# A change to a kernel

A Trainium2 kernel in raw Bass. Each change is traced through the code before it is run; then its result is given, and at the end why.

## The inputs

The reference program's inputs, by name, type and shape:

~~~text
dense_ctx: float32 [512, 16]
ids: int32 [512, 32]
tbl_0: float32 [1000, 64]
tbl_1: float32 [12500, 64]
tbl_2: float32 [125000, 64]
tbl_3: float32 [12500, 64]
tbl_4: float32 [1250, 64]
tbl_5: float32 [12500, 64]
tbl_6: float32 [1250, 64]
tbl_7: float32 [12500, 64]
tbl_8: float32 [1250, 64]
tbl_9: float32 [1000, 64]
tbl_10: float32 [12500, 64]
tbl_11: float32 [1000, 64]
tbl_12: float32 [12500, 64]
tbl_13: float32 [1000, 64]
tbl_14: float32 [12500, 64]
tbl_15: float32 [125000, 64]
tbl_16: float32 [12500, 64]
tbl_17: float32 [1250, 64]
tbl_18: float32 [12500, 64]
tbl_19: float32 [1000, 64]
tbl_20: float32 [1000, 64]
tbl_21: float32 [12500, 64]
tbl_22: float32 [1250, 64]
tbl_23: float32 [1250, 64]
tbl_24: float32 [12500, 64]
tbl_25: float32 [1250, 64]
tbl_26: float32 [12500, 64]
tbl_27: float32 [12500, 64]
tbl_28: float32 [12500, 64]
tbl_29: float32 [12500, 64]
tbl_30: float32 [1000, 64]
tbl_31: float32 [1250, 64]
W_top1: float32 [512, 512]
b_top1: float32 [512]
W_top2: float32 [512, 256]
b_top2: float32 [256]
W_top3: float32 [256, 1]
L0_rec_w: float32 [496, 64, 64]
~~~

## The kernel

This version passes the check below.

~~~python
from contextlib import ExitStack
import concourse.bass as bass
from concourse import mybir
F32 = mybir.dt.float32
F32R = mybir.dt.float32r
BF16 = mybir.dt.bfloat16
I32 = mybir.dt.int32
ALU = mybir.AluOpType
ACT = mybir.ActivationFunctionType
P = 128
FIELDS = 32
EMBED = 64
BATCH = 512
BT = BATCH // P
MS = FIELDS // 2
GS = FIELDS // 4
DENSE = 16
N1, N2 = 512, 256
SPLIT_RING = 3
SLOTS = 4
PRODUCT_RING = 8
GATHER_RING = 4
POOL_SPLITS_FROM = 8
SUM_LAG = 4
SPLIT_AHEAD = 2
def pair(i, j):
    return i * (FIELDS - 1) - i * (i - 1) // 2 + j - i - 1
def lane_of(i, m):
    before = sum(2 * (MS - 1 - a // 2) for a in range(i % 4, i, 4))
    return before + 2 * (m - i // 2 - 1)
def chunks_of(m):
    return (2 * m + 3) // 4
def first_chunk(m):
    return sum(chunks_of(a) for a in range(m))
def chunk_list():
    return [(m, c) for m in range(MS) for c in range(chunks_of(m))]
def schedule():
    GATHER, POOL_SPLIT, BLOCK, TRANSPOSES, LANDING = 3.1, 3.7, 2, 4, 6
    chunks = chunk_list()
    gathers = [(m, f, t) for m in range(MS) for f in range(2) for t in range(BT)]
    steps, landed = [], {}
    pool = tensor = 0
    gathered = split = taken = 0
    parts_age = None
    def gather_until(limit):
        nonlocal pool, gathered
        while gathered < len(gathers) and gathers[gathered][0] < taken + GATHER_RING and pool < limit:
            steps.append(("gather", *gathers[gathered]))
            pool += GATHER
            landed[gathers[gathered][0]] = pool + LANDING
            gathered += 1
    def split_chunk():
        nonlocal pool, split
        if split < len(chunks):
            if chunks[split][0] >= POOL_SPLITS_FROM:
                gather_until(tensor)
                pool = max(pool, tensor) + POOL_SPLIT
            steps.append(("weights", split))
            split += 1
    def take_fields(now):
        nonlocal tensor, taken, parts_age
        if taken == MS:
            return
        if now:
            gather_until(float("inf") if gathered < 8 * (taken + 1) else tensor)
            tensor = max(tensor, landed[taken])
        if parts_age is None and gathered >= 8 * (taken + 1) and tensor >= landed[taken]:
            steps.append(("parts", taken))
            parts_age = 0
        if parts_age is not None and (now or parts_age >= 3):
            steps.append(("transposes", taken))
            tensor += TRANSPOSES
            taken += 1
            parts_age = None
    steps.append(("diagonals", 0))
    for _ in range(SPLIT_AHEAD):
        split_chunk()
    for m in range(MS):
        if taken == m:
            take_fields(True)
        gather_until(tensor)
        steps.append(("diagonal", m))
        if m % 2 and m // 2 + 1 < GS:
            steps.append(("diagonals", m // 2 + 1))
        for i in range(2 * m):
            steps.append(("block", m, i))
            tensor += BLOCK
            if parts_age is not None:
                parts_age += 1
            if i % 4 == 0:
                split_chunk()
            gather_until(tensor)
            take_fields(False)
    assert taken == MS and gathered == len(gathers) and split == len(chunks)
    return steps
def dlrm_tower(nc, dense_ctx, ids, tables, W_top1, b_top1, W_top2, b_top2, W_top3, w, out):
    STEPS = schedule()
    slot_at = {}
    product_at = {}
    split_at = {}
    for s in STEPS:
        if s[0] == "transposes":
            for f in range(min(2, FIELDS - 1 - 2 * s[1])):
                slot_at["T", s[1], f] = len(slot_at)
            slot_at["E", s[1]] = len(slot_at)
        elif s[0] == "diagonal":
            slot_at["D", s[1]] = len(slot_at)
        elif s[0] == "block":
            slot_at[s[1:]] = len(slot_at)
            product_at[s[1:]] = len(product_at)
        elif s[0] in ("weights", "diagonals"):
            split_at[s] = len(split_at)
    by_slot = {n: k for k, n in slot_at.items()}
    BLOCKS = len(product_at)
    block_of = {n: k for k, n in product_at.items()}
    chunks = chunk_list()
    def loads_of(g, c):
        return sum(5 if c < a else 6 for a in range(g % 2, g + 1, 2) if c <= a)
    def by_pool(step):
        return step[0] == "weights" and chunks[step[1]][0] >= POOL_SPLITS_FROM
    low_at = {}
    for s in STEPS:
        if s in split_at:
            low_at[s] = sum(by_pool(a) == by_pool(s) for a in low_at)
    with ExitStack() as ctx:
        def sb(name, shape, dt=F32):
            return ctx.enter_context(nc.sbuf_tensor(name, shape, dt))
        def sem(name):
            return ctx.enter_context(nc.semaphore(name))
        ids_sb = sb("ids_sb", [P, BT, FIELDS], I32)
        gathered = sb("gathered", [P, GATHER_RING, BT, 2, EMBED])
        parts = sb("parts", [P, 2, BT, 2, 2, EMBED])
        e_parts = sb("e_parts", [P, FIELDS - 1, BATCH], F32R)
        e_pairs = sb("e_pairs", [P, MS, BATCH])
        raw_rows = [4 * (GS - 1), 4 * GS]
        raw = [sb(f"raw{h}", [P, raw_rows[h], 4, EMBED]) for h in range(2)]
        w_high = sb("w_high", [P, SPLIT_RING, 4, 2 * EMBED], F32R)
        w_low = sb("w_low", [P, SPLIT_RING, 4, 2 * EMBED], F32R)
        d_high = sb("d_high", [P, 2, 2, 2, EMBED], F32R)
        d_low = sb("d_low", [P, 2, 2, 2, EMBED], F32R)
        products = sb("products", [P, PRODUCT_RING, BATCH])
        d_products = sb("d_products", [P, BATCH])
        selector = sb("selector", [P, 2 * 32])
        identity = sb("identity", [P, P])
        zero_row = sb("zero_row", [1, BATCH], BF16)
        dense_sb = sb("dense_sb", [P, BT, 32])
        b1_sb = sb("b1_sb", [P, N1 // P])
        b2_sb = sb("b2_sb", [P, N2 // P])
        w3_sb = sb("w3_sb", [P, N2 // P])
        tail = raw[0][:].rearrange("p i j l -> p (i j l)")
        w1_sb = tail[:, 0:4 * N1].rearrange("p (t n) -> p t n", t=4)
        w2_sb = tail[:, 4 * N1:4 * N1 + 4 * N2].rearrange("p (t n) -> p t n", t=4)
        z_sb = tail[:, 3072:3072 + 4 * BATCH].rearrange("p (t b) -> p t b", t=4)
        h1_sb = tail[:, 5120:5120 + 4 * BATCH].rearrange("p (t b) -> p t b", t=4)
        h2_sb = e_pairs[:, 0:2, :]
        y_sb = e_pairs[0:1, 2, :]
        z_ps = ctx.enter_context(nc.psum_tensor("z_ps", [P, 4, BATCH], F32))
        slots = ctx.enter_context(nc.psum_tensor("slots", [P, SLOTS, BATCH], F32))
        ids_loaded = sem("ids_loaded")
        small_loaded = sem("small_loaded")
        w1_loaded = sem("w1_loaded")
        raw_loaded = [[sem(f"raw{h}_rows{4 * c}_loaded") for c in range(GS)] for h in range(2)]
        fields_gathered = [sem(f"fields_gathered{h}") for h in range(GATHER_RING)]
        constants_ready = sem("constants_ready")
        identity_ready = sem("identity_ready")
        dense_cleared = sem("dense_cleared")
        parts_high = sem("parts_high")
        parts_ready = sem("parts_ready")
        w_high_ready = sem("w_high_ready")
        w_low_vector = sem("w_low_vector")
        w_low_pool = sem("w_low_pool")
        slot_filled = sem("slot_filled")
        slot_copied = sem("slot_copied")
        products_ready = sem("products_ready")
        diagonals_ready = sem("diagonals_ready")
        diagonals_summed = sem("diagonals_summed")
        products_summed = sem("products_summed")
        z_copied = [sem("z_copied_act"), sem("z_copied_dve")]
        h1_filled = sem("h1_filled")
        h1_ready = [sem("h1_ready_act"), sem("h1_ready_dve")]
        h2_filled = sem("h2_filled")
        h2_ready = [sem("h2_ready_act"), sem("h2_ready_dve")]
        y_filled = sem("y_filled")
        y_ready = sem("y_ready")
        y_stored = sem("y_stored")
        def wait_split(engine, *step):
            engine.wait_ge(w_low_pool if by_pool(step) else w_low_vector, low_at[step] + 1)
        def wait_rows_split(engine, g, c):
            if c < chunks_of(2 * g + 1):
                wait_split(engine, "weights", first_chunk(2 * g + 1) + c)
            if c == g:
                wait_split(engine, "diagonals", g)
        def wait_group_split(engine, g):
            wait_rows_split(engine, g, g)
        def copies_before(n):
            return sum(by_slot[a][0] in ("T", "E") for a in range(n))
        def raw_chunk(m, c):
            g = m // 2
            rows = min(4, 2 * m - 4 * c)
            j = 2 * (m % 2)
            return raw[g % 2][:, 4 * c:4 * c + rows, j:j + 2, :], rows
        def raw_diagonals(g):
            flat = raw[g % 2][:].rearrange("p i j l -> p (i j) l")
            return flat[:, 16 * g + 1:16 * g + 12:10, :]
        W1_LOADS = 2 + MS + sum(
            1 + (lane_of(i, MS - 1) + 1) // 32 - lane_of(i, i // 2 + 1) // 32 for i in range(FIELDS - 2))
        def low_part(engine, c):
            src, rows = raw_chunk(*chunks[c])
            low, high = (x[:, c % SPLIT_RING, 0:rows, :].rearrange("p i (j l) -> p i j l", j=2)
                         for x in (w_low, w_high[:].bitcast(F32)))
            return engine.tensor_tensor(low, src, high, ALU.subtract)
        block = ctx.enter_context(nc.Block())
        @block.sync
        def _(sp):
            sp.dma_start(ids_sb[:], ids.rearrange("(t p) f -> p t f", p=P)).then_inc(ids_loaded, 16)
            def load_raw(g, c):
                for i in range(4 * c, min(4 * c + 4, 4 * g + 3)):
                    j = max(4 * g, i + 1)
                    k = 4 * g + 4 - j
                    src = w[pair(i, j):pair(i, j) + k, :, :].rearrange("p k l -> k p l")
                    for half in range(1 if c < g else 2):
                        sp.dma_start(raw[g % 2][64 * half:64 * half + 64, i, 4 - k:4, :], src
                                     ).then_inc(raw_loaded[g % 2][c], 16)
            def copy_raw(g, c):
                if c < g:
                    sp.wait_ge(raw_loaded[g % 2][c], 16 * (loads_of(g, c) - 1))
                    sp.dma_start(raw[g % 2][64:128, 4 * c:4 * c + 4, :, :],
                                 raw[g % 2][0:64, 4 * c:4 * c + 4, :, :]).then_inc(raw_loaded[g % 2][c], 16)
            before = None
            for g in range(GS):
                for c in range(g + 1):
                    if g >= 2 and c < g - 1:
                        wait_rows_split(sp, g - 2, c)
                    load_raw(g, c)
                    if before:
                        copy_raw(*before)
                    before = g, c
            wait_group_split(sp, GS - 2)
            sp.dma_start(w2_sb, W_top2.rearrange("(t p) n -> p t n", p=P)).then_inc(w1_loaded, 16)
            n = 1
            for i in range(FIELDS - 2):
                lane, row, left = lane_of(i, i // 2 + 1), pair(i, 2 * (i // 2 + 1)), 2 * (MS - 1 - i // 2)
                while left:
                    t, r = lane // 32, lane % 32
                    k = min(left, 32 - r)
                    at = 32 * (i % 4) + r
                    sp.dma_start(w1_sb[at:at + k, t, :], W_top1[row:row + k, :]).then_inc(w1_loaded, 16)
                    lane, row, left, n = lane + k, row + k, left - k, n + 1
            for m in range(MS):
                row = pair(2 * m, 2 * m + 1)
                sp.dma_start(w1_sb[80 + m:81 + m, 3, :], W_top1[row:row + 1, :]).then_inc(w1_loaded, 16)
            sp.dma_start(w1_sb[112:128, 3, :], W_top1[N1 - DENSE:N1, :]).then_inc(w1_loaded, 16)
            assert n + MS + 1 == W1_LOADS
            sp.wait_ge(y_ready, 1)
            sp.dma_start(out.rearrange("b o -> o b"), y_sb).then_inc(y_stored, 16)
            sp.wait_ge(y_stored, 16)
        @block.gpsimd
        def _(pool):
            pool.wait_ge(constants_ready, 3)
            pool.affine_select(out=identity[:], in_=identity[:], compare_op=ALU.not_equal, fill=1.0,
                               base=0, pattern=[[-1, P]], channel_multiplier=1).then_inc(identity_ready, 1)
            pool.wait_ge(ids_loaded, 16)
            for s in STEPS:
                if s[0] == "gather":
                    m, f, t = s[1:]
                    if m >= GATHER_RING and f == t == 0:
                        pool.wait_ge(slot_filled, slot_at["E", m - GATHER_RING] + 1)
                    pool.indirect_dma_start(
                        out=gathered[:, m % GATHER_RING, t, f, :], out_offset=None,
                        in_=tables[2 * m + f],
                        in_offset=bass.IndirectOffsetOnAxis(
                            ap=ids_sb[:, t, 2 * m + f:2 * m + f + 1], axis=0),
                    ).then_inc(fields_gathered[m % GATHER_RING], 16)
                elif by_pool(s):
                    c = s[1]
                    pool.wait_ge(w_high_ready, split_at[s] + 1)
                    low_part(nc.gpsimd, c).then_inc(w_low_pool, 1)
        @block.scalar
        def _(act):
            act.wait_ge(dense_cleared, 1)
            act.dma_start(dense_sb[:, :, 16:32], dense_ctx.rearrange("(t p) d -> p t d", p=P)
                          ).then_inc(small_loaded, 16)
            act.dma_start(b1_sb[:], b_top1.rearrange("(t p) -> p t", p=P),
                          allow_slow_non_contiguous=True).then_inc(small_loaded, 16)
            act.dma_start(b2_sb[:], b_top2.rearrange("(t p) -> p t", p=P),
                          allow_slow_non_contiguous=True).then_inc(small_loaded, 16)
            act.dma_start(w3_sb[:], W_top3.rearrange("(t p) o -> p (t o)", p=P),
                          allow_slow_non_contiguous=True).then_inc(small_loaded, 16)
            for s in STEPS:
                if s[0] == "parts":
                    m = s[1]
                    act.wait_ge(fields_gathered[m % GATHER_RING], 16 * 2 * BT * (m // GATHER_RING + 1))
                    if m >= 2:
                        act.wait_ge(slot_filled, slot_at["E", m - 2])
                    nc.scalar.activation(
                        parts[:, m % 2, :, :, 0, :].bitcast(F32R).rearrange("p t f k -> p (t f) k"),
                        gathered[:, m % GATHER_RING, :, :, :].rearrange("p t f k -> p (t f) k"),
                        ACT.Copy).then_inc(parts_high, 1)
                elif s[0] == "transposes":
                    m = s[1]
                    for f in range(min(2, FIELDS - 1 - 2 * m)):
                        n = slot_at["T", m, f]
                        act.wait_ge(slot_filled, n + 1)
                        nc.scalar.activation(e_parts[:, 2 * m + f, :], slots[:, n % SLOTS, :],
                                             ACT.Copy).then_inc(slot_copied, 1)
                    n = slot_at["E", m]
                    act.wait_ge(slot_filled, n + 1)
                    nc.scalar.activation(e_pairs[:, m, :], slots[:, n % SLOTS, :],
                                         ACT.Copy).then_inc(slot_copied, 1)
                elif s[0] == "weights":
                    c, (m, at) = s[1], chunks[s[1]]
                    act.wait_ge(raw_loaded[m // 2 % 2][at], 16 * loads_of(m // 2, at))
                    if c >= SPLIT_RING:
                        pm, pc = chunks[c - SPLIT_RING]
                        act.wait_ge(slot_filled, slot_at[pm, min(4 * pc + 3, 2 * pm - 1)] + 1)
                    src, rows = raw_chunk(m, at)
                    nc.scalar.activation(
                        w_high[:, c % SPLIT_RING, 0:rows, :].rearrange("p i (j l) -> p i j l", j=2), src,
                        ACT.Copy).then_inc(w_high_ready, 1)
                elif s[0] == "diagonals":
                    g = s[1]
                    act.wait_ge(raw_loaded[g % 2][g], 16 * loads_of(g, g))
                    if g >= 2:
                        act.wait_ge(slot_filled, slot_at["D", 2 * g - 3] + 1)
                    src = raw_diagonals(g).unsqueeze(2).broadcast_to((P, 2, 2, EMBED))
                    nc.scalar.activation(d_high[:, g % 2, :, :, :], src, ACT.Copy).then_inc(w_high_ready, 1)
            act.wait_ge(products_summed, BLOCKS)
            wait_group_split(act, GS - 2)
            for t in (0, 2):
                nc.scalar.activation(z_sb[:, t, :], z_ps[:, t, :], ACT.Copy).then_inc(z_copied[0], 1)
            act.wait_ge(small_loaded, 64)
            for t in (0, 2):
                act.wait_ge(h1_filled, t + 1)
                nc.scalar.activation(h1_sb[:, t, :], slots[:, t, :], ACT.Relu,
                                     bias=b1_sb[:, t:t + 1]).then_inc(h1_ready[0], 1)
            act.wait_ge(h2_filled, 1)
            nc.scalar.activation(h2_sb[:, 0, :], z_ps[:, 0, :], ACT.Relu,
                                 bias=b2_sb[:, 0:1]).then_inc(h2_ready[0], 1)
            act.wait_ge(y_filled, 1)
            nc.scalar.activation(y_sb, z_ps[0:1, 2, :], ACT.Copy).then_inc(y_ready, 1)
        @block.vector
        def _(dve):
            nc.vector.memset(dense_sb[:], 0.0).then_inc(dense_cleared, 1)
            nc.vector.memset(selector[:], 0.0).then_inc(constants_ready, 1)
            nc.vector.memset(zero_row[:], 0.0).then_inc(constants_ready, 1)
            nc.vector.memset(identity[:], 0.0).then_inc(constants_ready, 1)
            dve.wait_ge(constants_ready, 3)
            nc.vector.memset(selector[0:64, 31:32], 1.0).then_inc(constants_ready, 1)
            nc.vector.memset(selector[64:128, 32:33], 1.0).then_inc(constants_ready, 1)
            for s in STEPS:
                if s[0] == "parts":
                    m = s[1]
                    dve.wait_ge(parts_high, m + 1)
                    nc.vector.tensor_tensor(
                        parts[:, m % 2, :, :, 1, :].rearrange("p t f k -> p (t f) k"),
                        gathered[:, m % GATHER_RING, :, :, :].rearrange("p t f k -> p (t f) k"),
                        parts[:, m % 2, :, :, 0, :].rearrange("p t f k -> p (t f) k"),
                        ALU.subtract).then_inc(parts_ready, 1)
                elif s[0] == "weights" and not by_pool(s):
                    dve.wait_ge(w_high_ready, split_at[s] + 1)
                    low_part(nc.vector, s[1]).then_inc(w_low_vector, 1)
                elif s[0] == "diagonals":
                    g = s[1]
                    dve.wait_ge(w_high_ready, split_at[s] + 1)
                    src = raw_diagonals(g).unsqueeze(2).broadcast_to((P, 2, 2, EMBED))
                    nc.vector.tensor_tensor(d_low[:, g % 2, :, :, :], src,
                                            d_high[:, g % 2, :, :, :].bitcast(F32),
                                            ALU.subtract).then_inc(w_low_vector, 1)
                elif s[0] == "diagonal":
                    m = s[1]
                    n = slot_at["D", m]
                    dve.wait_ge(slot_copied, copies_before(slot_at["E", m] + 1))
                    if m % 2 == 0 and m:
                        dve.wait_ge(diagonals_summed, m // 2)
                    dve.wait_ge(slot_filled, n + 1)
                    half = 64 * (m % 2)
                    nc.vector.tensor_tensor(
                        d_products[half:half + 64, :], slots[64:128, n % SLOTS, :], e_pairs[64:128, m, :],
                        ALU.mult).then_inc(diagonals_ready, 1)
                elif s[0] == "block":
                    m, i = s[1:]
                    n, q = slot_at[m, i], product_at[m, i]
                    if q >= PRODUCT_RING:
                        dve.wait_ge(products_summed, q - PRODUCT_RING + 1)
                    dve.wait_ge(slot_filled, n + 1)
                    nc.vector.tensor_tensor(
                        products[:, q % PRODUCT_RING, :], slots[:, n % SLOTS, :], e_pairs[:, m, :],
                        ALU.mult).then_inc(products_ready, 1)
            dve.wait_ge(products_summed, BLOCKS)
            for t in (1, 3):
                nc.vector.tensor_copy(z_sb[:, t, :], z_ps[:, t, :]).then_inc(z_copied[1], 1)
            dve.wait_ge(small_loaded, 64)
            for t in (1, 3):
                dve.wait_ge(h1_filled, t + 1)
                nc.vector.tensor_scalar(h1_sb[:, t, :], slots[:, t, :], b1_sb[:, t:t + 1], 0.0,
                                        ALU.add, ALU.max).then_inc(h1_ready[1], 1)
            dve.wait_ge(h2_filled, 2)
            nc.vector.tensor_scalar(h2_sb[:, 1, :], z_ps[:, 1, :], b2_sb[:, 1:2], 0.0,
                                    ALU.add, ALU.max).then_inc(h2_ready[1], 1)
        @block.tensor
        def _(pe):
            pe.wait_ge(constants_ready, 5)
            for t in range(4):
                for q in range(4):
                    nc.tensor.matmul(z_ps[32 * q:32 * q + 32, t, :], zero_row[:, 0:32], zero_row[:],
                                     start=True, stop=False, skip_group_check=True)
            pe.wait_ge(identity_ready, 1)
            pe.wait_ge(small_loaded, 64)
            for t in range(BT):
                nc.tensor.matmul(z_ps[96:128, 3, P * t:P * t + P], dense_sb[:, t, :], identity[:],
                                 start=False, stop=False, skip_group_check=True)
            def free_slot(n):
                if n >= SLOTS:
                    before = by_slot[n - SLOTS]
                    if before[0] in ("T", "E"):
                        pe.wait_ge(slot_copied, copies_before(n - SLOTS + 1))
                    elif before[0] == "D":
                        pe.wait_ge(diagonals_ready, before[1] + 1)
                    else:
                        pe.wait_ge(products_ready, product_at[before] + 1)
            def sum_blocks(first, count):
                pe.wait_ge(products_ready, first + count)
                for q in range(first, first + count):
                    m, i = block_of[q]
                    lane, quadrant = lane_of(i, m), i % 4
                    t, r = lane // 32, lane % 32
                    last = nc.tensor.matmul(z_ps[32 * quadrant:32 * quadrant + 32, t, :],
                                            selector[:, 31 - r:63 - r], products[:, q % PRODUCT_RING, :],
                                            start=False, stop=m == MS - 1, skip_group_check=True)
                last.then_inc(products_summed, count)
            def sum_diagonals(g):
                pe.wait_ge(diagonals_ready, 2 * g + 2)
                r = DENSE + 2 * g
                nc.tensor.matmul(z_ps[64:96, 3, :], selector[:, 31 - r:63 - r], d_products[:], start=False,
                                 stop=g == GS - 1, skip_group_check=True).then_inc(diagonals_summed, 1)
            summed = d_summed = 0
            for s in STEPS:
                if s[0] == "transposes":
                    m = s[1]
                    pe.wait_ge(parts_ready, m + 1)
                    for f in range(min(2, FIELDS - 1 - 2 * m)):
                        n = slot_at["T", m, f]
                        free_slot(n)
                        for t in range(BT):
                            last = nc.tensor.transpose(
                                slots[:, n % SLOTS, P * t:P * t + P],
                                parts[:, m % 2, t, f, :, :].rearrange("p h k -> p (h k)"), identity[:])
                        last.then_inc(slot_filled, 1)
                    n = slot_at["E", m]
                    free_slot(n)
                    for t in range(BT):
                        last = nc.tensor.transpose(
                            slots[:, n % SLOTS, P * t:P * t + P],
                            gathered[:, m % GATHER_RING, t, :, :].rearrange("p f k -> p (f k)"), identity[:])
                    last.then_inc(slot_filled, 1)
                elif s[0] == "diagonal":
                    m = s[1]
                    n = slot_at["D", m]
                    if m % 2 == 0 and d_summed < m // 2:
                        sum_diagonals(d_summed)
                        d_summed += 1
                    pe.wait_ge(slot_copied, copies_before(slot_at["T", m, 0] + 1))
                    wait_split(pe, "diagonals", m // 2)
                    free_slot(n)
                    for part, weights in enumerate((d_high, d_low)):
                        last = nc.tensor.matmul(
                            slots[:, n % SLOTS, :],
                            weights[:, m // 2 % 2, m % 2, :, :].rearrange("p c l -> p (c l)"),
                            e_parts[:, 2 * m, :], start=part == 0, stop=part == 1)
                    last.then_inc(slot_filled, 1)
                elif s[0] == "block":
                    m, i = s[1:]
                    n, q = slot_at[m, i], product_at[m, i]
                    c = first_chunk(m) + i // 4
                    if i % 4 == 0:
                        wait_split(pe, "weights", c)
                    if i >= 2 * m - 2:
                        pe.wait_ge(slot_copied, copies_before(slot_at["T", i // 2, i % 2] + 1))
                    free_slot(n)
                    for part, weights in enumerate((w_high, w_low)):
                        last = nc.tensor.matmul(slots[:, n % SLOTS, :], weights[:, c % SPLIT_RING, i % 4, :],
                                                e_parts[:, i, :], start=part == 0, stop=part == 1)
                    last.then_inc(slot_filled, 1)
                    if q + 1 - summed >= SUM_LAG + 4:
                        sum_blocks(summed, 4)
                        summed += 4
                        if m % 2 and i >= 6 and d_summed == m // 2:
                            sum_diagonals(d_summed)
                            d_summed += 1
            if d_summed < GS:
                sum_diagonals(d_summed)
            while summed < BLOCKS:
                sum_blocks(summed, 4)
                summed += 4
            pe.wait_ge(w1_loaded, 16 * W1_LOADS)
            pe.wait_ge(z_copied[0], 1)
            for n in range(N1 // P):
                for k in range(4):
                    if n == 0 and k:
                        pe.wait_ge(z_copied[k % 2], k // 2 + 1)
                    last = nc.tensor.matmul(slots[:, n, :], w1_sb[:, k, P * n:P * n + P],
                                            z_sb[:, k, :], start=k == 0, stop=k == 3)
                last.then_inc(h1_filled, 1)
            for n in range(N2 // P):
                for k in range(4):
                    if n == 0:
                        pe.wait_ge(h1_ready[k % 2], k // 2 + 1)
                    last = nc.tensor.matmul(z_ps[:, n, :], w2_sb[:, k, P * n:P * n + P],
                                            h1_sb[:, k, :], start=k == 0, stop=k == 3)
                last.then_inc(h2_filled, 1)
            for k in range(N2 // P):
                pe.wait_ge(h2_ready[k % 2], 1)
                last = nc.tensor.matmul(z_ps[0:1, 2, :], w3_sb[:, k:k + 1], h2_sb[:, k, :],
                                        start=k == 0, stop=k == 1)
            last.then_inc(y_filled, 1)
def kernel(**inputs):
    import numpy as np
    import concourse.bacc as bacc
    from concourse.bass_utils import run_bass_kernel_spmd
    nc = bacc.Bacc("TRN2", target_bir_lowering=False, num_devices=1)
    arrays, aps = {}, {}
    for name, value in inputs.items():
        a = np.ascontiguousarray(value)
        arrays[f"in_{name}"] = a
        aps[name] = nc.dram_tensor(f"in_{name}", a.shape, mybir.dt.from_np(a.dtype),
                                   kind="ExternalInput").ap()
    out = nc.dram_tensor("out_y", (BATCH, 1), F32, kind="ExternalOutput").ap()
    dlrm_tower(nc, aps["dense_ctx"], aps["ids"], [aps[f"tbl_{f}"] for f in range(FIELDS)],
               aps["W_top1"], aps["b_top1"], aps["W_top2"], aps["b_top2"], aps["W_top3"],
               aps["L0_rec_w"], out)
    r = run_bass_kernel_spmd(nc, [arrays], core_ids=[0])
    return r.results[0]["out_y"]
~~~

## The check

Each version is built for the chip and then run in the instruction-level simulator with its race detector on. The run must end, and the outputs must be finite and agree with the reference within bounds. A version can fail by a data race, a semaphore race, a deadlock, NaN or inf, wrong values, a read of memory that it has not written, or a refusal by the build. The simulator fills memory that was never written with NaN and refuses most reads of bytes that still belong to an earlier tile. The race detector takes semaphore waits and drains, with what follows from them, as order. Queue order serves between TensorE's matmuls and transposes, except in the row-tile case below; on another engine it does not order a compute instruction's write after an earlier compute instruction's read, whatever the distance. It also counts as data races, when nothing orders them, two engines on one PSUM bank and 32-partition quadrant, reads included; two matmuls from different row tiles of one tiling mode into one bank and quadrant; and two Pool instructions in which different Q7 cores both read or both write the same 16 partitions, the cores being counted from each operand's start partition. A wait on an engine's compute instruction covers its earlier compute instructions. Most reads of SBUF or PSUM bytes last written under another tensor's name are refused, padding included.

## Change 1, to the kernel above

~~~diff
--- before.py
+++ after.py
@@ -22,6 +22,7 @@
 GATHER_RING = 4
 POOL_SPLITS_FROM = 8
 SUM_LAG = 4
+LOWS_AFTER = 2
 SPLIT_AHEAD = 2
 def pair(i, j):
     return i * (FIELDS - 1) - i * (i - 1) // 2 + j - i - 1
@@ -35,13 +36,13 @@
 def chunk_list():
     return [(m, c) for m in range(MS) for c in range(chunks_of(m))]
 def schedule():
-    GATHER, POOL_SPLIT, BLOCK, TRANSPOSES, LANDING = 3.1, 3.7, 2, 4, 6
+    GATHER, POOL_SPLIT, BLOCK, TRANSPOSES, LANDING = 3.1, 3.7, 2, 1.5, 6
     chunks = chunk_list()
     gathers = [(m, f, t) for m in range(MS) for f in range(2) for t in range(BT)]
     steps, landed = [], {}
     pool = tensor = 0
     gathered = split = taken = 0
-    parts_age = None
+    lows_due = None
     def gather_until(limit):
         nonlocal pool, gathered
         while gathered < len(gathers) and gathers[gathered][0] < taken + GATHER_RING and pool < limit:
@@ -57,27 +58,27 @@
                 pool = max(pool, tensor) + POOL_SPLIT
             steps.append(("weights", split))
             split += 1
-    def take_fields(now):
-        nonlocal tensor, taken, parts_age
-        if taken == MS:
-            return
-        if now:
-            gather_until(float("inf") if gathered < 8 * (taken + 1) else tensor)
-            tensor = max(tensor, landed[taken])
-        if parts_age is None and gathered >= 8 * (taken + 1) and tensor >= landed[taken]:
-            steps.append(("parts", taken))
-            parts_age = 0
-        if parts_age is not None and (now or parts_age >= 3):
-            steps.append(("transposes", taken))
-            tensor += TRANSPOSES
-            taken += 1
-            parts_age = None
+    def take_fields():
+        nonlocal tensor, taken, lows_due
+        steps.append(("fields", taken))
+        tensor += TRANSPOSES
+        taken += 1
+        lows_due = LOWS_AFTER
+    def make_lows():
+        nonlocal lows_due
+        if lows_due is not None:
+            steps.append(("lows", taken - 1))
+            lows_due = None
     steps.append(("diagonals", 0))
     for _ in range(SPLIT_AHEAD):
         split_chunk()
     for m in range(MS):
         if taken == m:
-            take_fields(True)
+            gather_until(float("inf") if gathered < 8 * (m + 1) else tensor)
+            tensor = max(tensor, landed[m])
+            take_fields()
+        if taken == m + 1:
+            make_lows()
         gather_until(tensor)
         steps.append(("diagonal", m))
         if m % 2 and m // 2 + 1 < GS:
@@ -85,12 +86,17 @@
         for i in range(2 * m):
             steps.append(("block", m, i))
             tensor += BLOCK
-            if parts_age is not None:
-                parts_age += 1
+            if lows_due is not None:
+                lows_due -= 1
+                if lows_due <= 0:
+                    make_lows()
             if i % 4 == 0:
                 split_chunk()
             gather_until(tensor)
-            take_fields(False)
+            if (lows_due is None and taken < MS and gathered >= 8 * (taken + 1)
+                    and tensor >= landed[taken]):
+                take_fields()
+    make_lows()
     assert taken == MS and gathered == len(gathers) and split == len(chunks)
     return steps
 def dlrm_tower(nc, dense_ctx, ids, tables, W_top1, b_top1, W_top2, b_top2, W_top3, w, out):
@@ -99,9 +105,7 @@
     product_at = {}
     split_at = {}
     for s in STEPS:
-        if s[0] == "transposes":
-            for f in range(min(2, FIELDS - 1 - 2 * s[1])):
-                slot_at["T", s[1], f] = len(slot_at)
+        if s[0] == "fields":
             slot_at["E", s[1]] = len(slot_at)
         elif s[0] == "diagonal":
             slot_at["D", s[1]] = len(slot_at)
@@ -129,8 +133,7 @@
             return ctx.enter_context(nc.semaphore(name))
         ids_sb = sb("ids_sb", [P, BT, FIELDS], I32)
         gathered = sb("gathered", [P, GATHER_RING, BT, 2, EMBED])
-        parts = sb("parts", [P, 2, BT, 2, 2, EMBED])
-        e_parts = sb("e_parts", [P, FIELDS - 1, BATCH], F32R)
+        e_parts = sb("e_parts", [P, FIELDS, BATCH], F32R)
         e_pairs = sb("e_pairs", [P, MS, BATCH])
         raw_rows = [4 * (GS - 1), 4 * GS]
         raw = [sb(f"raw{h}", [P, raw_rows[h], 4, EMBED]) for h in range(2)]
@@ -164,13 +167,13 @@
         constants_ready = sem("constants_ready")
         identity_ready = sem("identity_ready")
         dense_cleared = sem("dense_cleared")
-        parts_high = sem("parts_high")
-        parts_ready = sem("parts_ready")
+        fields_high = sem("fields_high")
+        fields_copied = sem("fields_copied")
+        fields_low = sem("fields_low")
         w_high_ready = sem("w_high_ready")
         w_low_vector = sem("w_low_vector")
         w_low_pool = sem("w_low_pool")
         slot_filled = sem("slot_filled")
-        slot_copied = sem("slot_copied")
         products_ready = sem("products_ready")
         diagonals_ready = sem("diagonals_ready")
         diagonals_summed = sem("diagonals_summed")
@@ -192,8 +195,6 @@
                 wait_split(engine, "diagonals", g)
         def wait_group_split(engine, g):
             wait_rows_split(engine, g, g)
-        def copies_before(n):
-            return sum(by_slot[a][0] in ("T", "E") for a in range(n))
         def raw_chunk(m, c):
             g = m // 2
             rows = min(4, 2 * m - 4 * c)
@@ -287,26 +288,15 @@
             act.dma_start(w3_sb[:], W_top3.rearrange("(t p) o -> p (t o)", p=P),
                           allow_slow_non_contiguous=True).then_inc(small_loaded, 16)
             for s in STEPS:
-                if s[0] == "parts":
+                if s[0] == "fields":
                     m = s[1]
-                    act.wait_ge(fields_gathered[m % GATHER_RING], 16 * 2 * BT * (m // GATHER_RING + 1))
-                    if m >= 2:
-                        act.wait_ge(slot_filled, slot_at["E", m - 2])
-                    nc.scalar.activation(
-                        parts[:, m % 2, :, :, 0, :].bitcast(F32R).rearrange("p t f k -> p (t f) k"),
-                        gathered[:, m % GATHER_RING, :, :, :].rearrange("p t f k -> p (t f) k"),
-                        ACT.Copy).then_inc(parts_high, 1)
-                elif s[0] == "transposes":
-                    m = s[1]
-                    for f in range(min(2, FIELDS - 1 - 2 * m)):
-                        n = slot_at["T", m, f]
-                        act.wait_ge(slot_filled, n + 1)
-                        nc.scalar.activation(e_parts[:, 2 * m + f, :], slots[:, n % SLOTS, :],
-                                             ACT.Copy).then_inc(slot_copied, 1)
                     n = slot_at["E", m]
                     act.wait_ge(slot_filled, n + 1)
+                    nc.scalar.activation(e_parts[0:64, 2 * m, :], slots[0:64, n % SLOTS, :], ACT.Copy)
+                    nc.scalar.activation(e_parts[64:128, 2 * m + 1, :], slots[64:128, n % SLOTS, :],
+                                         ACT.Copy).then_inc(fields_high, 1)
                     nc.scalar.activation(e_pairs[:, m, :], slots[:, n % SLOTS, :],
-                                         ACT.Copy).then_inc(slot_copied, 1)
+                                         ACT.Copy).then_inc(fields_copied, 1)
                 elif s[0] == "weights":
                     c, (m, at) = s[1], chunks[s[1]]
                     act.wait_ge(raw_loaded[m // 2 % 2][at], 16 * loads_of(m // 2, at))
@@ -348,14 +338,16 @@
             nc.vector.memset(selector[0:64, 31:32], 1.0).then_inc(constants_ready, 1)
             nc.vector.memset(selector[64:128, 32:33], 1.0).then_inc(constants_ready, 1)
             for s in STEPS:
-                if s[0] == "parts":
+                if s[0] == "lows":
                     m = s[1]
-                    dve.wait_ge(parts_high, m + 1)
+                    n = slot_at["E", m]
+                    dve.wait_ge(fields_high, m + 1)
                     nc.vector.tensor_tensor(
-                        parts[:, m % 2, :, :, 1, :].rearrange("p t f k -> p (t f) k"),
-                        gathered[:, m % GATHER_RING, :, :, :].rearrange("p t f k -> p (t f) k"),
-                        parts[:, m % 2, :, :, 0, :].rearrange("p t f k -> p (t f) k"),
-                        ALU.subtract).then_inc(parts_ready, 1)
+                        e_parts[64:128, 2 * m, :], slots[0:64, n % SLOTS, :],
+                        e_parts[0:64, 2 * m, :].bitcast(F32), ALU.subtract)
+                    nc.vector.tensor_tensor(
+                        e_parts[0:64, 2 * m + 1, :], slots[64:128, n % SLOTS, :],
+                        e_parts[64:128, 2 * m + 1, :].bitcast(F32), ALU.subtract).then_inc(fields_low, 1)
                 elif s[0] == "weights" and not by_pool(s):
                     dve.wait_ge(w_high_ready, split_at[s] + 1)
                     low_part(nc.vector, s[1]).then_inc(w_low_vector, 1)
@@ -369,7 +361,7 @@
                 elif s[0] == "diagonal":
                     m = s[1]
                     n = slot_at["D", m]
-                    dve.wait_ge(slot_copied, copies_before(slot_at["E", m] + 1))
+                    dve.wait_ge(fields_copied, m + 1)
                     if m % 2 == 0 and m:
                         dve.wait_ge(diagonals_summed, m // 2)
                     dve.wait_ge(slot_filled, n + 1)
@@ -412,8 +404,9 @@
             def free_slot(n):
                 if n >= SLOTS:
                     before = by_slot[n - SLOTS]
-                    if before[0] in ("T", "E"):
-                        pe.wait_ge(slot_copied, copies_before(n - SLOTS + 1))
+                    if before[0] == "E":
+                        pe.wait_ge(fields_copied, before[1] + 1)
+                        pe.wait_ge(fields_low, before[1] + 1)
                     elif before[0] == "D":
                         pe.wait_ge(diagonals_ready, before[1] + 1)
                     else:
@@ -435,18 +428,10 @@
                                  stop=g == GS - 1, skip_group_check=True).then_inc(diagonals_summed, 1)
             summed = d_summed = 0
             for s in STEPS:
-                if s[0] == "transposes":
+                if s[0] == "fields":
                     m = s[1]
-                    pe.wait_ge(parts_ready, m + 1)
-                    for f in range(min(2, FIELDS - 1 - 2 * m)):
-                        n = slot_at["T", m, f]
-                        free_slot(n)
-                        for t in range(BT):
-                            last = nc.tensor.transpose(
-                                slots[:, n % SLOTS, P * t:P * t + P],
-                                parts[:, m % 2, t, f, :, :].rearrange("p h k -> p (h k)"), identity[:])
-                        last.then_inc(slot_filled, 1)
                     n = slot_at["E", m]
+                    pe.wait_ge(fields_gathered[m % GATHER_RING], 16 * 2 * BT * (m // GATHER_RING + 1))
                     free_slot(n)
                     for t in range(BT):
                         last = nc.tensor.transpose(
@@ -459,7 +444,7 @@
                     if m % 2 == 0 and d_summed < m // 2:
                         sum_diagonals(d_summed)
                         d_summed += 1
-                    pe.wait_ge(slot_copied, copies_before(slot_at["T", m, 0] + 1))
+                    pe.wait_ge(fields_low, m + 1)
                     wait_split(pe, "diagonals", m // 2)
                     free_slot(n)
                     for part, weights in enumerate((d_high, d_low)):
@@ -474,8 +459,6 @@
                     c = first_chunk(m) + i // 4
                     if i % 4 == 0:
                         wait_split(pe, "weights", c)
-                    if i >= 2 * m - 2:
-                        pe.wait_ge(slot_copied, copies_before(slot_at["T", i // 2, i % 2] + 1))
                     free_slot(n)
                     for part, weights in enumerate((w_high, w_low)):
                         last = nc.tensor.matmul(slots[:, n % SLOTS, :], weights[:, c % SPLIT_RING, i % 4, :],
~~~

### Trace

1. The diff, hunk by hunk.
 - `LOWS_AFTER = 2` is added, and `TRANSPOSES` goes from 4 to 1.5.
 - `schedule()`: `parts`/`transposes` steps become `fields`/`lows`, with a countdown `lows_due`.
 - `slot_at`: the "T" slots go, so there is one "E" slot per m.
 - SBUF: `parts` is removed and `e_parts` grows from 31 to 32 rows.
 - Semaphores: `fields_high`, `fields_copied` and `fields_low` replace `parts_high`, `parts_ready` and `slot_copied`. `copies_before` is removed.
 - Scalar: three copies out of the E slot, two half-partition copies into `e_parts` and one full copy into `e_pairs`.
 - Vector: `lows` makes two subtracts that read the E slot and write the other halves of `e_parts`. The diagonal waits on `fields_copied`.
 - Tensor: `free_slot`, the transposes, the diagonal wait and the block wait change.

2. Space. `e_parts` gains 512 × 4 = 2048 bytes per partition. `parts` held 2·4·2·2·64·4 = 8192 bytes. The total falls by 6144 bytes.

3. Leftover names. `slot_at["T", ...]` was used in the scalar transposes, the tensor transposes, the diagonal wait and the block wait, and all four are rewritten or removed. `parts` has no user left. Nothing dangles.

4. Schedule, first trips. It begins with diagonals 0 and two weight splits. At m=0, `taken == 0`, so all eight gathers are emitted, then `("fields", 0)`. `taken` becomes 1 = m+1, so `make_lows()` appends `("lows", 0)` at once, followed by `("diagonal", 0)`. E0 has slot 0 and D0 has slot 1. At m=1, if fields 1 is not yet taken, the same pair is emitted: fields 1, lows 1, diagonal 1.

5. Could a `lows` fall more than three slots behind its E slot and deadlock `free_slot`? In a middle trip, fields m+1 is taken after a block of loop m at slot n. Two blocks (n+1, n+2) bring `lows_due` to 0, or the head of loop m+1 makes the lows before its diagonal. If fields m+2 was taken late in loop m, one diagonal may sit between, giving n+1..n+3. The first `free_slot` to need the low is n+4, which comes later in every stream. A new early take requires `lows_due is None`, so lows never overwrite one another. After the last fields, blocks remain or the closing `make_lows()` serves. No cycle appears.

6. Operand legality of the subtracts. Inputs are `slots[0:64, ...]` (PSUM) and `e_parts[0:64, ...].bitcast(F32)` (SBUF), output `e_parts[64:128, ...]`. Only one input is PSUM and one is SBUF, so the two-PSUM-input rule and the two-SBUF-quadrant hazard do not arise. Moving partitions 64:128 to 0:64 is already done by the diagonal product. The F32R output has the same form as `low_part`.

7. Data meaning. The E transpose places field 2m on partitions 0:64 and field 2m+1 on 64:128. For row 2m, high goes to 0:64 and low to 64:128. For row 2m+1, high goes to 64:128 and low to 0:64. The weights repeat on both 64-partition halves, so swapping halves does not change the sum. The value is right.

8. Waits for matmul readers of `e_parts`. The diagonal waits `fields_low >= m+1`. That increment follows the vector wait on `fields_high >= m+1`, which covers both high copies (the first carries no increment but is earlier on the same engine). Block (m, i) reads row i ≤ 2m-1, whose low was covered by the wait at diagonal m-1, so the removed block wait is closed there. `e_pairs` is read by the vector engine only after `fields_copied >= m+1` at diagonal m.

9. Gather ring reuse. Formerly scalar and vector also read `gathered`; now only the transposes do. Pool waits for `slot_filled` at E of m-4, after those transposes. Tensor waits 16·2·4·(m//4+1) = 128 for m=0..3, which matches eight DMAs of 16.

10. Who touches the E bank, and in what order? Scalar for m=0, n=0:
 `e_parts[0:64, 0, :] <- slots[0:64, 0, :]`;
 `e_parts[64:128, 1, :] <- slots[64:128, 0, :]` with `.then_inc(fields_high, 1)`;
 `e_pairs[:, 0, :] <- slots[:, 0, :]` with `.then_inc(fields_copied, 1)`.
 Vector for lows 0: `dve.wait_ge(fields_high, m + 1)`, that is 1, then reads `slots[0:64, 0, :]` and afterwards `slots[64:128, 0, :]`.
 Once `fields_high` is 1, scalar's third copy reads all 128 partitions of bank 0 while vector's first subtract reads partitions 0:64 of that bank. Are they ordered by anything?

11. Candidates. Vector's waits before lows 0 are `constants_ready`, `w_high_ready` for diagonals 0 and the two weight splits, and `fields_high`. All of those scalar increments precede the third copy. `fields_copied` is first waited by vector at `("diagonal", 0)`, after lows 0. In the other direction scalar never waits on `fields_low` between the second and third copies. Tensor's `fields_copied` wait is in `free_slot(4)`, later. So neither access is ordered before the other. The same holds for a pair at m=1.

12. Are two reads harmless? The Trainium skill's PSUM page states that ScalarE-read with VectorE-read on one bank and 32-partition quadrant raises `PSUM_COLLISION`, and that colliding readers mostly get wrong data. The check counts reads too. In time, the third copy is next in scalar's queue and the subtract is released by the second copy's completion, so quadrants 0 and 1 of bank 0 are accessed together. For a lows two blocks later the overlap may not occur in time, but no wait orders it either.

13. Remaining places. `free_slot` for E waits both `fields_copied` and `fields_low`, so the next tensor write of the bank is ordered. The tail uses `slots` after all products. These later E-slot rewrites are safe.

14. Weighing. Deadlock, space, values and uninitialised reads all close. The unordered scalar and vector reads of bank 0 at m=0 are present on every schedule and come first. The forecast is a data race reported as a PSUM bank conflict between the `e_pairs` copy and the first low subtract.

Verdict before the run: it fails with a data race (chance of passing: 4 in 100).

### Result

The version failed with a data race.

~~~text
PsumBankConflict: PSUM bank conflict (core 0): DVE READ(slots) and the earlier Activation READ(slots) both use PSUM bank 4, partitions 0-31, and nothing orders them: the earlier instruction is Activation instruction #10 and engine DVE is only synchronized with Activation instructions through #9.
Prior Instruction I-874 : ACT Activation out=[dt.float32@e_pairs_set:[[8192, 128], [1, 512]]] in=[dt.float32@slots_set:[[2048, 128], [1, 512]], 0, 1, 0] func=ActivationFunctionType.Copy  update:S[fields_copied]++1
Current Instruction I-1170 : DVE TensorTensor wait:S[fields_high]>=1 out=[dt.float32r@e_parts_set+1048576:[[16384, 64], [1, 512]]] in=[dt.float32@slots_set:[[2048, 64], [1, 512]], dt.float32@e_parts_set:[[16384, 64], [1, 512]]] op=AluOpType.subtract 
~~~

## Trying a fix

Steps 10 to 12 already found this fault. Prior I-874 is the `e_pairs` copy, Activation #10; current I-1170, the first low subtract, waits only for `fields_high`, hence #9. PSUM bank 4 is slot 0, after four `z_ps` banks. The subtracts must wait for `fields_copied`.

~~~diff
--- before.py
+++ after.py
@@ -342,5 +342,5 @@
                     m = s[1]
                     n = slot_at["E", m]
-                    dve.wait_ge(fields_high, m + 1)
+                    dve.wait_ge(fields_copied, m + 1)
                     nc.vector.tensor_tensor(
                         e_parts[64:128, 2 * m, :], slots[0:64, n % SLOTS, :],
~~~

`fields_copied` is incremented by the third Activation copy, so its wait covers both high copies and ends every ScalarE read of the E bank before the subtracts. Scalar needs nothing from lows m to reach that copy, so no cycle appears. `free_slot` still guards reuse, and `fields_high` merely counts unread. Memory use is unchanged. The remaining risk is a hidden fault, perhaps in slot distances or the F32R halves, but their recount closes. Chance of passing: 90 in 100.

The patched version passed the check.

The pass confirms the forecast: no second fault that the check finds stood behind the conflict, and no chip run was made. The one-line patch cures it and adds only needed order, giving up the overlap of the first subtract with the `e_pairs` copy. "The subtracts must wait for `fields_copied`" is too strong: issuing the `e_pairs` copy before the other two copies, with the wait on `fields_high` kept, would order them too. Now unread, `fields_high` could be removed.

## Why change 1 failed

By the check, two engines on one PSUM bank and quadrant need an order, reads included. Before the change only Activation read an E slot; DVE's subtract took `gathered` and `parts` from SBUF. A chip would be exposed too, by the PSUM page of the Trainium skill that step 12 cites. An overlap is likely at m=0, since both reads become ready when the second copy ends; not run.

The trace in hindsight. The forecast before the first run was right. Steps 10 and 11 decided it, naming the third copy against the first subtract.

Step 4 says that eight gathers are emitted at m=0. `gather_until(float("inf"))` stops only at `gathers[gathered][0] < taken + GATHER_RING`, so with `taken` 0 it emits the 32 gathers of m=0 to 3. The order of fields 0, lows 0 and diagonal 0 stands.

Steps 10, 12 and 14 put the conflict in "bank 0"; that is slot 0 of `slots`, not bank 0 of PSUM.

The failing run settles that read against read counts, but says nothing on steps 5 and 7. The patched version keeps that schedule and that layout of halves; its pass bears out their deadlock and value conclusions for the inputs of the check.

To carry over. When a change lets a second engine read a PSUM slot, check that each of its accesses is ordered, in either direction, with each of the other engine's accesses to that bank and quadrant, reads included. A wait on the instruction that produces its SBUF operand does not cover a later read by that engine.
